# Group-norm prologue reworked: quadrant mask built on chip, normalisation and first-weight splitting moved between engines

A Trainium2 kernel in raw Bass, reviewed for correctness before it was run.

## The reference

~~~python
import numpy as np
import jax
import jax.numpy as jnp
def _softmax(x, axis=-1):
    return jax.nn.softmax(x, axis=axis)
def _gelu(x):
    return jax.nn.gelu(x, approximate=True)
def _silu(x):
    return jax.nn.silu(x)
def _sigmoid(x):
    return jax.nn.sigmoid(x)
def _layernorm(x, axis=-1, eps=1e-05):
    m = jnp.mean(x, axis=axis, keepdims=True)
    v = jnp.var(x, axis=axis, keepdims=True)
    return (x - m) / jnp.sqrt(v + eps)
def _scatter_add(tgt, idx, src, axis=0):
    return tgt.at[idx].add(src)
def _segment_sum(src, seg, n):
    return jax.ops.segment_sum(src, seg, n)
kernel_name = 'mk_conv_preact_d1_conv_nchw128_r4_0f927a'
def setup_inputs(seed: int=0):
    np.random.seed(seed)
    _w = jnp.asarray
    def _rec_inputs():
        import jax
        import jax.numpy as jnp
        _gk = jax.random.key(seed)
        x = -0.0003929 + 0.9999 * jax.random.normal(jax.random.fold_in(_gk, 1), (2, 32, 64, 64), jnp.float32)
        return x
    x = _rec_inputs()
    def _L0_conv_setup():
        import jax, jax.numpy as jnp
        import numpy as np
        from jax import lax
        BN_EPS = 0.001
        BN_S = float(1.0 / np.sqrt(1.0 + BN_EPS))
        DN = ('NCHW', 'OIHW', 'NCHW')
        def conv3(x, w, stride):
            return lax.conv_general_dilated(x, w, (stride, stride), [(1, 1), (1, 1)], dimension_numbers=DN)
        def conv1x1(x, w, stride):
            return lax.conv_general_dilated(x, w, (stride, stride), [(0, 0), (0, 0)], dimension_numbers=DN)
        def deconv2(x, w):
            n, c, h, wd = x.shape
            y = jnp.einsum('nchw,cokl->nohkwl', x, w)
            return y.reshape(n, w.shape[1], 2 * h, 2 * wd)
        def basic_block(x, w1, w2, stride=1, ds=None):
            out = jax.nn.relu(conv3(x, w1, stride) * BN_S)
            out = conv3(out, w2, 1) * BN_S
            identity = conv1x1(x, ds, stride) * BN_S if ds is not None else x
            return jax.nn.relu(out + identity)
        key = jax.random.key(seed)
        ks = jax.random.split(key, 18)
        D = 32
        w33 = lambda k: jax.random.normal(k, (D, D, 3, 3), jnp.float32) * 0.04
        w11 = lambda k: jax.random.normal(k, (D, D, 1, 1), jnp.float32) * 0.12
        wT = lambda k: jax.random.normal(k, (D, D, 2, 2), jnp.float32) * 0.06
        return {'x': jax.random.normal(ks[0], (2, D, 64, 64), jnp.float32), 'e0b0c1': w33(ks[1]), 'e0b0c2': w33(ks[2]), 'e0b1c1': w33(ks[3]), 'e0b1c2': w33(ks[4]), 'e1b0c1': w33(ks[5]), 'e1b0c2': w33(ks[6]), 'e1b0ds': w11(ks[7]), 'e1b1c1': w33(ks[8]), 'e1b1c2': w33(ks[9]), 'e2b0c1': w33(ks[10]), 'e2b0c2': w33(ks[11]), 'e2b0ds': w11(ks[12]), 'e2b1c1': w33(ks[13]), 'e2b1c2': w33(ks[14]), 'dec0w': wT(ks[15]), 'dec1w': wT(ks[16])}
    _L0_conv_all = _L0_conv_setup()
    _L0_conv_in = {k: v for k, v in _L0_conv_all.items() if k in ('e0b0c1', 'e0b0c2', 'e0b1c1', 'e0b1c2', 'e1b0c1', 'e1b0c2', 'e1b0ds', 'e1b1c1', 'e1b1c2', 'e2b0c1', 'e2b0c2', 'e2b0ds', 'e2b1c1', 'e2b1c2', 'dec0w', 'dec1w')}
    del _L0_conv_all
    return {'x': x, 'L0_conv_e0b0c1': _L0_conv_in['e0b0c1'], 'L0_conv_e0b0c2': _L0_conv_in['e0b0c2'], 'L0_conv_e0b1c1': _L0_conv_in['e0b1c1'], 'L0_conv_e0b1c2': _L0_conv_in['e0b1c2'], 'L0_conv_e1b0c1': _L0_conv_in['e1b0c1'], 'L0_conv_e1b0c2': _L0_conv_in['e1b0c2'], 'L0_conv_e1b0ds': _L0_conv_in['e1b0ds'], 'L0_conv_e1b1c1': _L0_conv_in['e1b1c1'], 'L0_conv_e1b1c2': _L0_conv_in['e1b1c2'], 'L0_conv_e2b0c1': _L0_conv_in['e2b0c1'], 'L0_conv_e2b0c2': _L0_conv_in['e2b0c2'], 'L0_conv_e2b0ds': _L0_conv_in['e2b0ds'], 'L0_conv_e2b1c1': _L0_conv_in['e2b1c1'], 'L0_conv_e2b1c2': _L0_conv_in['e2b1c2'], 'L0_conv_dec0w': _L0_conv_in['dec0w'], 'L0_conv_dec1w': _L0_conv_in['dec1w']}
def reference(x, L0_conv_e0b0c1, L0_conv_e0b0c2, L0_conv_e0b1c1, L0_conv_e0b1c2, L0_conv_e1b0c1, L0_conv_e1b0c2, L0_conv_e1b0ds, L0_conv_e1b1c1, L0_conv_e1b1c2, L0_conv_e2b0c1, L0_conv_e2b0c2, L0_conv_e2b0ds, L0_conv_e2b1c1, L0_conv_e2b1c2, L0_conv_dec0w, L0_conv_dec1w):
    import jax
    import jax.numpy as jnp
    def _L0_conv_ref(x, e0b0c1, e0b0c2, e0b1c1, e0b1c2, e1b0c1, e1b0c2, e1b0ds, e1b1c1, e1b1c2, e2b0c1, e2b0c2, e2b0ds, e2b1c1, e2b1c2, dec0w, dec1w):
        import jax, jax.numpy as jnp
        import numpy as np
        from jax import lax
        BN_EPS = 0.001
        BN_S = float(1.0 / np.sqrt(1.0 + BN_EPS))
        DN = ('NCHW', 'OIHW', 'NCHW')
        def conv3(x, w, stride):
            return lax.conv_general_dilated(x, w, (stride, stride), [(1, 1), (1, 1)], dimension_numbers=DN)
        def conv1x1(x, w, stride):
            return lax.conv_general_dilated(x, w, (stride, stride), [(0, 0), (0, 0)], dimension_numbers=DN)
        def deconv2(x, w):
            n, c, h, wd = x.shape
            y = jnp.einsum('nchw,cokl->nohkwl', x, w)
            return y.reshape(n, w.shape[1], 2 * h, 2 * wd)
        def basic_block(x, w1, w2, stride=1, ds=None):
            out = jax.nn.relu(conv3(x, w1, stride) * BN_S)
            out = conv3(out, w2, 1) * BN_S
            identity = conv1x1(x, ds, stride) * BN_S if ds is not None else x
            return jax.nn.relu(out + identity)
        x = basic_block(x, e0b0c1, e0b0c2)
        x = basic_block(x, e0b1c1, e0b1c2)
        f0 = x
        x = basic_block(x, e1b0c1, e1b0c2, stride=2, ds=e1b0ds)
        x = basic_block(x, e1b1c1, e1b1c2)
        f1 = x
        x = basic_block(x, e2b0c1, e2b0c2, stride=2, ds=e2b0ds)
        x = basic_block(x, e2b1c1, e2b1c2)
        x = (jax.nn.relu(deconv2(x, dec0w) * BN_S) + f1) * BN_S
        x = (jax.nn.relu(deconv2(x, dec1w) * BN_S) + f0) * BN_S
        return x
    def _gn(v, G=32, eps=1e-05):
        B_, C_, H_, W_ = v.shape
        g = v.reshape(B_, G, C_ // G, H_, W_)
        m = jnp.mean(g, axis=(2, 3, 4), keepdims=True)
        s = jnp.var(g, axis=(2, 3, 4), keepdims=True)
        return ((g - m) / jnp.sqrt(s + eps)).reshape(v.shape)
    def _ln_c(v, eps=1e-06):
        m = jnp.mean(v, axis=1, keepdims=True)
        s = jnp.var(v, axis=1, keepdims=True)
        return (v - m) / jnp.sqrt(s + eps)
    def _ln_t(v, eps=1e-05):
        m = jnp.mean(v, axis=-1, keepdims=True)
        s = jnp.var(v, axis=-1, keepdims=True)
        return (v - m) / jnp.sqrt(s + eps)
    def _to_tokens(v):
        B_, C_, H_, W_ = v.shape
        return v.reshape(B_, C_, H_ * W_).transpose(0, 2, 1)
    def _from_tokens(t, like):
        B_, C_, H_, W_ = like.shape
        return t.transpose(0, 2, 1).reshape(B_, C_, H_, W_)
    x = x + _L0_conv_ref(_gn(x), L0_conv_e0b0c1, L0_conv_e0b0c2, L0_conv_e0b1c1, L0_conv_e0b1c2, L0_conv_e1b0c1, L0_conv_e1b0c2, L0_conv_e1b0ds, L0_conv_e1b1c1, L0_conv_e1b1c2, L0_conv_e2b0c1, L0_conv_e2b0c2, L0_conv_e2b0ds, L0_conv_e2b1c1, L0_conv_e2b1c2, L0_conv_dec0w, L0_conv_dec1w)
    return x
_drawn_inputs = setup_inputs
def setup_inputs(seed=0):
    import zlib
    import numpy as np
    out = dict(_drawn_inputs(seed))
    spreads = {}
    factors = {'L0_conv_e1b0c1': 3.184,
     'L0_conv_e1b0c2': 2.812,
     'L0_conv_e1b1c1': 4.951,
     'L0_conv_e1b1c2': 4.057,
     'L0_conv_e2b0c1': 8.0,
     'L0_conv_e2b0c2': 8.0,
     'L0_conv_e2b0ds': 8.0,
     'L0_conv_e2b1c1': 8.0,
     'L0_conv_e2b1c2': 8.0,
     'L0_conv_dec0w': 7.486}
    for name, (base, spread) in spreads.items():
        noise = np.random.default_rng([zlib.crc32(name.encode()), seed]).standard_normal(out[name].shape)
        drawn = base * np.exp(spread * noise) if base else spread * noise
        out[name] = jnp.asarray(drawn.astype(out[name].dtype))
    for name, factor in factors.items():
        out[name] = (out[name] * factor).astype(out[name].dtype)
    return out
~~~

## The kernel before

This version passed the check below.

Parts that the change does not touch are left out, as marked.

~~~python
from contextlib import ExitStack
from concourse import mybir
F32 = mybir.dt.float32
F32R = mybir.dt.float32r
BF16 = mybir.dt.bfloat16
ACT = mybir.ActivationFunctionType
ALU = mybir.AluOpType
IMAGES, CH, SIDE = 2, 32, 64
P = 4 * CH
BLOCKS = [SIDE // 2, SIDE // 4, SIDE // 8]
FRONT = [2, 2, 1]
EVEN_ROWS = [f + b + 1 for f, b in zip(FRONT, BLOCKS)]
EVEN_COLS = [38, 22, 12]
ODD_ROWS = [b + 1 for b in BLOCKS]
ODD_COLS = [BLOCKS[0] + 1, BLOCKS[1] + 1, BLOCKS[2] + 2]
FLAT_PITCH = BLOCKS[0] + 1
FLAT = (BLOCKS[0] + 2) * FLAT_PITCH + 2
ODD0_PITCH = 36
PITCH_1 = BLOCKS[1] + 1
FLAT_1 = (BLOCKS[1] + 2) * PITCH_1 + 2
RUN_1 = ODD_ROWS[1] * PITCH_1 + 1
ODD1_PITCH = BLOCKS[1] + 2
BN_SCALE = float(1.0 / (1.0 + 0.001) ** 0.5)
GN_EPS = 1e-5
BANK = 512
BANKS = 8
STATS = 6
STATS_ROWS = [(0, 10), (10, 12), (22, 10)]
VALUES = STATS * len(STATS_ROWS)
NORM_ROWS = [(0, 12), (12, 20)]
WARM_UP = [18, 11]
FILL = 2
LEAD = 1
LAST_ORDER = [(0, 0), (1, 0), (2, 0), (0, 1), (1, 1), (3, 0), (2, 1), (3, 1), (4, 0), (5, 0), (6, 0), (4, 1), (5, 1),
              (7, 0), (6, 1), (7, 1)]
RAW_SLOTS = 4
RELU_SLOTS = 4
WEIGHTS = [
    ("e0b0c1", 4, BN_SCALE), ("e0b0c2", 4, BN_SCALE), ("e0b1c1", 4, BN_SCALE), ("e0b1c2", 4, BN_SCALE),
    ("e1b0c1", 7, BN_SCALE), ("e1b0c2", 4, BN_SCALE), ("e1b0ds", 1, BN_SCALE),
    ("e1b1c1", 4, BN_SCALE), ("e1b1c2", 4, BN_SCALE),
    ("e2b0c1", 7, BN_SCALE), ("e2b0c2", 4, BN_SCALE), ("e2b0ds", 1, BN_SCALE),
    ("e2b1c1", 4, BN_SCALE), ("e2b1c2", 4, BN_SCALE),
    ("dec0w", 4, BN_SCALE), ("dec1w", 4, BN_SCALE ** 3),
]
STAGE_NAMES = [w[0] for w in WEIGHTS if not w[0].endswith("ds")]
STAGE = {name: s for s, name in enumerate(STAGE_NAMES)}
W_INDEX = {name: k for k, (name, _, _) in enumerate(WEIGHTS)}
WHOLE = [(1, 1), (1, 2), (2, 1), (2, 2), (0, 0)]
SIDES = [(0, 0, 2 * CH, 2 * CH, (0, 1)), (0, 2 * CH, 2 * CH, 2 * CH, (0, 2)),
         (1, 0, CH, CH, (1, 0)), (1, CH, 3 * CH, CH, (1, 0)),
         (1, 2 * CH, CH, CH, (2, 0)), (1, 3 * CH, 3 * CH, CH, (2, 0))]
SIDES_BY_ACT = {(1, 0): 2, (1, 1): 2, (2, 0): 3, (2, 1): 2}
class Stage:
# ... lines 55 to 64 left out
STAGES = [
# ... lines 66 to 80 left out
RELU_WIDTH = STAGES[0].rows * ODD_COLS[0] + 1
# ... lines 82 to 91 left out
PIECES = cut_pieces()
# ... lines 93 to 105 left out
def build(nc, x, consts, weights, out):
    ctx = ExitStack()
    with ctx:
        def sb(name, shape, dt=F32):
            return ctx.enter_context(nc.sbuf_tensor(name, shape, dt))
        def sem(name):
            return ctx.enter_context(nc.semaphore(name))
# ... lines 113 to 123 left out
        odd2 = sb("odd2", [P, 2, IMAGES, ODD_ROWS[2], ODD_COLS[2]], F32R)
        corner2 = sb("corner2", [P, 2, IMAGES, BLOCKS[2], BLOCKS[2]], F32R)
        odd1_size, corner1_size = 2 * IMAGES * ODD_ROWS[1] * ODD1_PITCH, 2 * IMAGES * BLOCKS[1] ** 2
        shared = sb("shared", [P, 3 * odd1_size + corner1_size], F32R)
        flat0 = shared[:, 0:2 * IMAGES * FLAT].rearrange("p (h i n) -> p h i n", h=2, i=IMAGES)
        sides_1 = shared[:, 0:4 * IMAGES * RUN_1].rearrange("p (s h i n) -> p s h i n", s=2, h=2, i=IMAGES)
# ... lines 130 to 135 left out
        sides_flat = shared[:, 0:8 * ODD_ROWS[2] * ODD_COLS[2]]
        sides = [None, sides_1, sides_flat.rearrange("p (s h i r c) -> p s h i r c", s=2, h=2, i=IMAGES,
                                                     r=ODD_ROWS[2])]
        up = shared[:, 3 * odd1_size:3 * odd1_size + corner1_size].rearrange("p (h q n) -> p h q n", h=2, q=2)
        inside = [sb(f"inside{v}", [P, IMAGES if v == 2 else 1, ODD_ROWS[v], ODD_COLS[v]]) for v in range(3)]
        zeros = sb("zeros", [P, BANK // 2], BF16)
        relu = sb("relu", [P, RELU_SLOTS, RELU_WIDTH])
        raw = sb("raw", [P, RAW_SLOTS, max(m for _, m, _ in WEIGHTS), P])
        w_sb = [sb(f"w_{n}", [P, 2, m, P], F32R) for n, m, _ in WEIGHTS]
        same_channel = sb("same_channel", [P, P + 4])
        quad_mask = same_channel[:, P:P + 4]
        eye_r = sb("eye_r", [P, P], F32R)
        stats = sb("stats", [P, IMAGES, VALUES])
        moments = sb("moments", [P, IMAGES, 2])
        eps4 = sb("eps4", [P, 2])
        scratch = sb("scratch", [P, IMAGES, 8])
        psum = ctx.enter_context(nc.psum_tensor("psum", [P, BANKS, BANK], F32))
        const_loaded = sem("const_loaded")
        eye_loaded = sem("eye_loaded")
        x_loaded = [[sem(f"x_loaded{i}_{h}") for h in range(len(STATS_ROWS))] for i in range(IMAGES)]
        w_loaded = [sem(f"w_loaded_{n}") for n, _, _ in WEIGHTS]
        zeros_set = sem("zeros_set")
        eye_ready = sem("eye_ready")
        ground_set = sem("ground_set")
        norm_step = sem("norm_step")
        stats_spread = sem("stats_spread")
        stats_summed = sem("stats_summed")
        moments_ready = sem("moments_ready")
        deviation = sem("deviation")
        scale_ready = sem("scale_ready")
        norm_ready = sem("norm_ready")
        norm_hi_first = sem("norm_hi_first")
        norm_hi = sem("norm_hi")
        norm_lo_first = sem("norm_lo_first")
        norm_lo = sem("norm_lo")
        w_hi = sem("w_hi")
        w_scaled = sem("w_scaled")
        w_lo_first = sem("w_lo_first")
        w_lo = sem("w_lo")
        summed = sem("summed")
        relu_ready = sem("relu_ready")
        hi_ready = sem("hi_ready")
        lo_ready = sem("lo_ready")
        lo_kept = sem("lo_kept")
        hi_direct = sem("hi_direct")
        lo_direct = sem("lo_direct")
# ... lines 182 to 186 left out
        corner_ready = sem("corner_ready")
        skip1_ready = sem("skip1_ready")
        skip0_scaled = sem("skip0_scaled")
        skip0_added = sem("skip0_added")
        skip0_ready = sem("skip0_ready")
        result_ready = sem("result_ready")
        stored = sem("stored")
        def wait_w_lo(engine, k):
            if k == 0:
                engine.wait_ge(w_lo_first, 2)
            else:
                engine.wait_ge(w_lo, k)
        def even_inside(level, half, images, row, rows):
            f, b = FRONT[level], BLOCKS[level]
            at = even[level][:, half, images[0]:images[-1] + 1, f + row:f + row + rows, f:f + b]
            return at if len(images) > 1 else at[:, 0]
        def flat_inside(half, images, row, rows):
            start = (row + 1) * FLAT_PITCH + 1
            lines = flat0[:, half, images[0], start:start + rows * FLAT_PITCH]
# ... lines 206 to 217 left out
        def made_by(piece, half):
# ... lines 219 to 225 left out
            return lo_ready if stage.residual is None else lo_kept
        def wait_half(engine, index, half):
            signal = made_by(PIECES[index], half)
            engine.wait_ge(signal, sum(made_by(p, half) is signal for p in PIECES[:index + 1]))
        def wait_relu(engine, index):
            if STAGES[PIECES[index].stage].from_bank:
                wait_half(engine, index, 1)
            else:
                engine.wait_ge(relu_ready, sum(not STAGES[p.stage].from_bank for p in PIECES[:index + 1]))
        def bank_of(piece):
            return psum[:, piece.index % BANKS, :]
# ... lines 237 to 249 left out
        def split_of(piece, half):
# ... lines 251 to 261 left out
            return even_inside(stage.level, half, piece.images, piece.row, piece.rows)
        def up_lo(engine, piece, signal):
            wait_relu(engine, piece.index)
            wait_half(engine, piece.index, 0)
            engine.tensor_tensor(split_of(piece, 1), fp32_of(piece), split_of(piece, 0).bitcast(F32),
                                 ALU.subtract).then_inc(signal, 1)
        def side_copy(level, image, copy):
            side, to, start, count, (sy, sx) = copy
# ... lines 270 to 277 left out
        def corner_copy(level, image, q):
            f, b, i, j = FRONT[level - 1], BLOCKS[level - 1], q // 2, q % 2
            if level == 1:
                first = PITCH_1 + 1
                source = split0[0:CH, :, image, i, j, first:first + BLOCKS[1] * PITCH_1].rearrange(
                    "p h (r c) -> p h r c", c=PITCH_1)[:, :, :, 0:BLOCKS[1]]
            else:
                source = even[level - 1][0:CH, :, image, f + i:f + b:2, f + j:f + b:2]
            return corner[level - 1][CH * q:CH * q + CH, :, image], source.bitcast(F32)
        def source_of_level(level, image):
            return last_piece(STAGE["e0b1c2" if level == 1 else "e1b1c2"], [image], BLOCKS[level - 1] - 1)
        LEVEL0 = [p for p in PIECES if STAGES[p.stage].level == 0 and STAGES[p.stage].kind != "dec1"]
        LAST = [p for p in PIECES if STAGES[p.stage].kind == "dec1"]
        DEC0 = [p for p in PIECES if STAGES[p.stage].kind == "dec0"]
        spare = result[:].rearrange("p n c -> p (n c)")
        scaled = spare[:, 0:4 * P].rearrange("p (m c) -> p m c", m=4)
        eye = spare[:, 4 * P:5 * P]
        spread = spare[:, 5 * P:5 * P + IMAGES * 4 * VALUES].rearrange("p (i q s) -> p i q s", i=IMAGES, q=4)
        block = ctx.enter_context(nc.Block())
        @block.sync
        def _(sp):
            def load_x(image):
                for n, (row, rows) in enumerate(STATS_ROWS):
                    sp.dma_start(x_sb[:, image, row:row + rows, :],
                                 x[:, image, row:row + rows, :]).then_inc(x_loaded[image][n], 16)
            load_x(0)
            sp.dma_start(same_channel[:], consts[:, 0:P + 4]).then_inc(const_loaded, 16)
            for k, (name, products, _) in enumerate(WEIGHTS):
                if k >= RAW_SLOTS:
                    wait_w_lo(sp, k - RAW_SLOTS)
                sp.dma_start(raw[:, k % RAW_SLOTS, 0:products, :], weights[k][:]).then_inc(w_loaded[k], 16)
                if k == 0:
                    load_x(1)
                if k == 1:
                    sp.dma_start(eye, consts[:, P + 4:]).then_inc(eye_loaded, 16)
            stores = [(0, 1), (1, 1), (2, 2), (4, 2), (6, 2)]
            for first, count in stores:
                sp.wait_ge(result_ready, first + count)
                sp.dma_start(out[:, first:first + count], result[:, first:first + count]).then_inc(stored, 16)
            sp.wait_ge(stored, 16 * len(stores))
        @block.gpsimd
        def _(pool):
            first = FLAT_PITCH + 1
            every = flat0.bitcast(F32).rearrange("p h i n -> p (h i) n")
            pool.memset(every[:, :, 0:first], 0.0)
            pool.memset(every[:, :, BLOCKS[0] * FLAT_PITCH + first - 1:], 0.0)
            pool.memset(every[:, :, first - 1 + FLAT_PITCH:BLOCKS[0] * FLAT_PITCH + 1:FLAT_PITCH],
                        0.0).then_inc(zeros_set, 1)
            def ground_1(lines):
                pool.memset(lines[:, :, 0:PITCH_1 + 1], 0.0)
                pool.memset(lines[:, :, (BLOCKS[1] + 1) * PITCH_1:], 0.0)
                pool.memset(lines[:, :, 2 * PITCH_1:(BLOCKS[1] + 1) * PITCH_1:PITCH_1], 0.0).then_inc(zeros_set, 1)
            ground_1(split0[:].bitcast(F32).rearrange("p h i a b n -> p (h i a b) n"))
            for v in (1, 2):
                f, b = FRONT[v], BLOCKS[v]
                maps = even[v][:].bitcast(F32).rearrange("p h i r c -> p (h i) r c")
                pool.memset(maps[:, :, 0:f, :], 0.0)
                pool.memset(maps[:, :, f + b:, :], 0.0)
                pool.memset(maps[:, :, f:f + b, 0:f], 0.0)
                pool.memset(maps[:, :, f:f + b, f + b:], 0.0).then_inc(zeros_set, 1)
            pool.wait_ge(w_scaled, 1)
            pool.wait_ge(w_hi, 1)
            for half in range(2):
                at = slice(2 * half, 2 * half + 2)
                pool.tensor_tensor(w_sb[0][:, 1, at], scaled[:, at], w_sb[0][:, 0, at].bitcast(F32),
                                   ALU.subtract).then_inc(w_lo_first, 1)
            for image in range(IMAGES):
                row, rows = NORM_ROWS[1]
                pool.wait_ge(norm_ready, (image + 1) * len(NORM_ROWS))
                pool.wait_ge(norm_hi, image + 1)
                pool.tensor_tensor(flat_inside(1, [image], row, rows), normed[:, image, row:row + rows, :],
                                   flat_inside(0, [image], row, rows).bitcast(F32),
                                   ALU.subtract).then_inc(norm_lo, 1)
            for piece in LEVEL0:
                if STAGES[piece.stage].residual is None:
                    wait_half(pool, piece.index, 0)
                    pool.tensor_tensor(split_of(piece, 1), fp32_of(piece), split_of(piece, 0).bitcast(F32),
                                       ALU.subtract).then_inc(lo_ready, 1)
            pool.wait_ge(summed, last_piece(STAGE["e0b1c2"], range(IMAGES), BLOCKS[0] - 1) + 1)
            ground_1(flat1.bitcast(F32).rearrange("p h i n -> p (h i) n"))
            for image in range(IMAGES):
                wait_half(pool, last_piece(STAGE["e1b0c1"], [image], 0), 1)
                pool.wait_ge(skip0_scaled, image + 1)
                pool.tensor_tensor(normed[:, image], normed[:, image], x_sb[:, image], ALU.add).then_inc(skip0_added, 1)
            wait_half(pool, source_of_level(2, IMAGES - 1), 1)
            pool.wait_ge(sides_by_dve, 2 * IMAGES)
            for q in range(4):
                i, j = q // 2, q % 2
                hi, lo = [even_inside(1, half, range(IMAGES), 0, BLOCKS[1])[:, :, i::2, j::2].bitcast(F32)
                          for half in range(2)]
                last = pool.tensor_tensor(skip1[:, i, :, j], hi, lo, ALU.add)
            last.then_inc(skip1_ready, 1)
            up_lo(pool, DEC0[1], up_lo_second)
        @block.scalar
        def _(act):
            def weights_hi(k):
                _, products, scale = WEIGHTS[k]
                act.wait_ge(w_loaded[k], 16)
                act.activation(w_sb[k][:, 0], raw[:, k % RAW_SLOTS, 0:products, :], ACT.Copy,
                               scale=scale).then_inc(w_hi, 1)
            def gather_corners(level, image, quadrants=range(4)):
                for q in quadrants:
                    last = act.activation(*corner_copy(level, image, q), ACT.Copy)
                if quadrants[-1] == 3:
                    last.then_inc(corner_ready, 1)
            def gather_sides(level, image):
                wait_half(act, source_of_level(level, image), 1)
                for copy in SIDES[:SIDES_BY_ACT[level, image]]:
                    target, source = side_copy(level, image, copy)
                    last = act.activation(target, source, ACT.Copy)
                last.then_inc(sides_by_act, 1)
            act.wait_ge(ground_set, 1)
            act.activation(scratch[:, 0, 7:8], eps4[:, 0:1], ACT.Sqrt)
            weights_hi(0)
            for image in range(IMAGES):
                act.wait_ge(moments_ready, image + 1)
                act.activation(scratch[:, image, 0:1], moments[:, image, 1:2], ACT.Sqrt,
                               bias=eps4[:, 0:1], scale=4.0).then_inc(deviation, 1)
                if image == 0:
                    act.activation(scaled, raw[:, 0, 0:4, :], ACT.Copy, scale=BN_SCALE).then_inc(w_scaled, 1)
                act.wait_ge(scale_ready, image + 1)
                if image == 0:
                    act.wait_ge(zeros_set, 1)
                row, rows = NORM_ROWS[1]
                act.activation(flat_inside(0, [image], row, rows), x_sb[:, image, row:row + rows, :],
                               ACT.Identity, bias=scratch[:, image, 6:7],
                               scale=scratch[:, image, 5:6]).then_inc(norm_hi, 1)
            act.wait_ge(eye_loaded, 16)
            act.activation(eye_r[:], eye, ACT.Copy).then_inc(eye_ready, 1)
            for piece in LEVEL0:
                wait_relu(act, piece.index)
                if STAGES[piece.stage].name == "e0b1c2":
                    for i in range(2):
                        last = act.activation(planes_inside(0, piece.images[0], i, piece.row // 2, piece.rows // 2),
                                              fp32_of(piece)[:, i::2].rearrange("p r (c b) -> p b r c", b=2), ACT.Relu)
                    last.then_inc(hi_ready, 1)
                else:
                    act.activation(split_of(piece, 0), fp32_of(piece), ACT.Relu).then_inc(hi_ready, 1)
                if piece.index + 1 < len(WEIGHTS):
                    weights_hi(piece.index + 1)
                if piece is LEVEL0[-3]:
                    gather_sides(1, 0)
                if piece is LEVEL0[-2]:
                    gather_corners(1, 0, range(0, 2))
            def scale_skip0(image):
                act.activation(normed[:, image], block0[:, image], ACT.Relu, scale=BN_SCALE).then_inc(skip0_scaled, 1)
            scale_skip0(0)
            gather_sides(1, 1)
# ... lines 426 to 432 left out
            for image in range(IMAGES):
                act.wait_ge(skip0_added, image + 1)
                for q in range(4):
                    for i in range(2):
# ... lines 437 to 440 left out
                last.then_inc(skip0_ready, 1)
            wait_relu(act, DEC0[1].index)
            act.activation(split_of(DEC0[1], 0), fp32_of(DEC0[1]), ACT.Copy).then_inc(up_hi_second, 1)
        @block.vector
        def _(dve):
            steps = [0]
            def step(instruction):
                steps[0] += 1
                instruction.then_inc(norm_step, 1)
                dve.wait_ge(norm_step, steps[0])
            def weights_lo(k):
                _, products, scale = WEIGHTS[k]
                dve.wait_ge(w_hi, k + 1)
                dve.scalar_tensor_tensor(out=w_sb[k][:, 1], in0=raw[:, k % RAW_SLOTS, 0:products, :], scalar=scale,
                                         in1=w_sb[k][:, 0].bitcast(F32), op0=ALU.mult,
                                         op1=ALU.subtract).then_inc(w_lo, 1)
            def norm(image):
                for n, (row, rows) in enumerate(STATS_ROWS):
                    dve.wait_ge(x_loaded[image][n], 16)
                    last = dve.bn_stats(stats[:, image, STATS * n:STATS * (n + 1)], x_sb[:, image, row:row + rows, :])
                step(last)
                if image == 0:
                    dve.wait_ge(const_loaded, 16)
                dve.tensor_tensor(spread[:, image], stats[:, image].unsqueeze(1).to_broadcast([P, 4, VALUES]),
                                  quad_mask.unsqueeze(2).to_broadcast([P, 4, VALUES]),
                                  ALU.mult).then_inc(stats_spread, 1)
                dve.wait_ge(stats_summed, image + 1)
                dve.bn_aggr(moments[:, image], psum[:, BANKS - 1, 0:4 * VALUES]).then_inc(moments_ready, 1)
                mean, s = moments[:, image, 0:1], scratch[:, image]
                dve.wait_ge(moments_ready, image + 1)
                step(dve.tensor_scalar(s[:, 1:2], moments[:, image, 1:2], 4.0, 4.0 * GN_EPS, ALU.mult, ALU.add))
                dve.reciprocal(s[:, 3:4], s[:, 1:2]).then_inc(norm_step, 1)
                steps[0] += 1
                dve.wait_ge(deviation, image + 1)
                step(dve.reciprocal(s[:, 2:3], s[:, 0:1]))
                step(dve.scalar_tensor_tensor(out=s[:, 5:6], in0=s[:, 3:4], scalar=s[:, 0:1], in1=s[:, 2:3],
                                              op0=ALU.mult, op1=ALU.add))
                if image == 0:
                    dve.wait_ge(zeros_set, 1)
                row, rows = NORM_ROWS[0]
                dve.tensor_scalar(flat_inside(0, [image], row, rows), x_sb[:, image, row:row + rows, :], mean,
                                  s[:, 5:6], ALU.subtract, ALU.mult).then_inc(norm_hi_first, 1)
                dve.tensor_scalar(s[:, 6:7], s[:, 5:6], mean, -1.0, ALU.mult, ALU.mult).then_inc(scale_ready, 1)
                for n, (row, rows) in enumerate(NORM_ROWS):
                    dve.tensor_scalar(normed[:, image, row:row + rows, :], x_sb[:, image, row:row + rows, :], mean,
                                      s[:, 5:6], ALU.subtract, ALU.mult).then_inc(norm_ready, 1)
                    if n == 0:
                        dve.wait_ge(norm_ready, image * len(NORM_ROWS) + 1)
                        dve.wait_ge(norm_hi_first, image + 1)
                        dve.tensor_tensor(flat_inside(1, [image], row, rows), normed[:, image, row:row + rows, :],
                                          flat_inside(0, [image], row, rows).bitcast(F32),
                                          ALU.subtract).then_inc(norm_lo_first, 1)
            dve.memset(zeros[:], 0.0)
            dve.memset(eps4[:], 4.0 * GN_EPS).then_inc(ground_set, 1)
            def masks(levels):
                for v in levels:
                    last = dve.memset(inside[v][:], 1.0)
                step(last)
                for v in levels:
                    b = BLOCKS[v]
                    for m in range(IMAGES if v == 2 else 1):
# ... lines 502 to 506 left out
                        for i in range(2):
                            dve.memset(mask[64 * i:64 * i + 32, 1 - i:b + 1 - i, 0:1], 0.0)
                            last = dve.memset(mask[64 * i + 32:64 * i + 64, 1 - i:b + 1 - i, b:b + 1], 0.0)
                step(last)
            def side_copies(level, image, first, count):
                for copy in SIDES[first:first + count]:
                    last = dve.tensor_copy(*side_copy(level, image, copy))
                if first + count == len(SIDES):
                    last.then_inc(sides_by_dve, 1)
            masks([0])
            norm(0)
            norm(1)
            masks([1, 2])
            for piece in PIECES[:DEC0[0].index]:
                stage = STAGES[piece.stage]
                image, rows = piece.images[0], slice(piece.row, piece.row + piece.rows)
                dve.wait_ge(summed, piece.index + 1)
                sums = blocks_in(bank_of(piece), piece)
                if stage.residual is None and not stage.from_bank and piece.index >= RELU_SLOTS:
                    before = PIECES[piece.index - RELU_SLOTS]
                    wait_half(dve, before.index, 1)
                if stage.kind in ("odd", "down"):
                    mask = inside[stage.level][:] if len(piece.images) > 1 else inside[stage.level][:, 0, rows, :]
                for target, signal in ([(split_of(piece, 0), hi_direct)] if stage.direct else []) + \
                        ([] if stage.from_bank else [(fp32_of(piece), relu_ready)]):
                    if stage.kind in ("odd", "down"):
                        last = dve.scalar_tensor_tensor(out=target, in0=sums, scalar=0.0, in1=mask,
                                                        op0=ALU.max, op1=ALU.mult)
                    elif stage.residual == "normed":
                        last = dve.tensor_tensor(target, normed[:, image, rows, :], sums, ALU.add)
                    elif stage.residual == "block0":
                        last = dve.scalar_tensor_tensor(out=target, in0=block0[:, image, rows, :], scalar=0.0,
                                                        in1=sums, op0=ALU.max, op1=ALU.add)
                    else:
                        last = dve.tensor_scalar(target, sums, 0.0, None, ALU.max)
                    last.then_inc(signal, 1)
                if 0 < piece.index < len(WEIGHTS):
                    weights_lo(piece.index)
                if piece is LEVEL0[-2]:
                    wait_half(dve, LEVEL0[-3].index, 1)
                    side_copies(1, 0, 2, 2)
                if stage.direct:
# ... lines 549 to 552 left out
                    if stage.from_bank:
                        for one in range(len(piece.images)) if len(piece.images) > 1 else [slice(None)]:
                            last = dve.scalar_tensor_tensor(out=lo[:, one], in0=sums[:, one], scalar=0.0,
                                                            in1=hi[:, one], op0=ALU.max, op1=ALU.subtract)
                        last.then_inc(lo_direct, 1)
                    else:
                        dve.tensor_tensor(lo, fp32_of(piece), hi, ALU.subtract).then_inc(lo_direct, 1)
                elif stage.residual is not None:
                    wait_half(dve, piece.index, 0)
# ... lines 562 to 569 left out
                    else:
                        dve.scalar_tensor_tensor(out=split_of(piece, 1), in0=fp32_of(piece), scalar=0.0,
                                                 in1=split_of(piece, 0).bitcast(F32), op0=ALU.max,
                                                 op1=ALU.subtract).then_inc(lo_kept, 1)
                if piece is LEVEL0[-2]:
                    side_copies(1, 0, 4, 2)
# ... lines 576 to 600 left out
        def _(pe):
            def products(target, terms, first=True, final=True, skip=False):
                for n, (w, moving) in enumerate(terms):
                    last = pe.matmul(target, w, moving, start=(first and n == 0),
                                     stop=(final and n == len(terms) - 1), skip_group_check=skip)
                return last
            def wait_source(piece, half):
                last = last_row_read(piece)
                if piece.stage == 0:
                    second = last >= NORM_ROWS[1][0]
                    pe.wait_ge(norm_lo_first if half else norm_hi_first, piece.images[0] + 1)
                    if second:
                        pe.wait_ge(norm_lo if half else norm_hi, piece.images[0] + 1)
                else:
                    wait_half(pe, last_piece(piece.stage - 1, piece.images, last), half)
            def sum_stats(image):
                pe.wait_ge(stats_spread, image + 1)
                pe.matmul(psum[:, BANKS - 1, 0:4 * VALUES], same_channel[:, 0:P],
                          spread[:, image].rearrange("p q s -> p (q s)"),
                          start=True, stop=True).then_inc(stats_summed, 1)
            def warm_up(count, bank=BANKS - 2):
                for _ in range(count):
                    pe.matmul(psum[:, bank, 0:256], zeros[:, 0:P], zeros[:, 0:256], start=True, stop=True)
            pe.wait_ge(ground_set, 1)
            warm_up(WARM_UP[0])
            sum_stats(0)
            warm_up(WARM_UP[1])
            pe.wait_ge(zeros_set, 1)
            for piece in PIECES[:DEC0[0].index]:
                stage = STAGES[piece.stage]
                k = W_INDEX[stage.name]
                w = w_sb[k]
                images, level = piece.images, stage.level
                at = slice(images[0], images[-1] + 1)
                if piece.index >= BANKS:
                    wait_relu(pe, piece.index - BANKS)
                if piece.stage == STAGE["e1b0c1"]:
                    pe.wait_ge(zeros_set, 4)
                if piece.stage == STAGE["e1b1c1"]:
                    pe.wait_ge(zeros_set, 5)
                target = blocks_in(bank_of(piece), piece)
                flat_columns = piece.rows * FLAT_PITCH + piece.rows * FLAT_PITCH % 2
# ... lines 643 to 674 left out
                else:
                    source, origin, stride, shifts, cols = even[level - 1], FRONT[level - 1] - 2, 2, 3, ODD_COLS[level]
                def moving(half, s):
                    if stage.name == "e1b0c1":
                        sy, sx = s // shifts, s % shifts
# ... lines 680 to 691 left out
                    return blocks if len(images) > 1 else blocks[:, 0]
                pe.wait_ge(w_hi, k + 1)
                if level == 2 and stage.kind != "down":
                    wait_relu(pe, piece.index + 1 - BANKS)
                    warm_up(FILL, (piece.index + 1) % BANKS)
                if stage.kind == "down":
# ... lines 698 to 707 left out
                    else:
                        wait_source(piece, 0)
                        wait_w_lo(pe, k)
                        products(target, [(w[:, part, n], m) for part in range(2) for n, m in enumerate(whole[0])],
                                 final=False)
                    wait_source(piece, 1)
                    products(target, [(w[:, 0, n], m) for n, m in enumerate(whole[1])], first=False, final=False,
                             skip=level == 2)
                    pe.wait_ge(sides_by_act, (level - 1) * IMAGES + images[-1] + 1)
                    pe.wait_ge(sides_by_dve, (level - 1) * IMAGES + images[-1] + 1)
                    terms = []
                    for side in range(2):
                        hi, lo = [sides[level][:, side, half, at] for half in range(2)]
                        if len(images) == 1:
                            hi, lo = hi[:, 0], lo[:, 0]
                        n = len(WHOLE) + side
                        terms += [(w[:, 0, n], hi), (w[:, 1, n], hi), (w[:, 0, n], lo)]
                    products(target, terms, first=False, skip=level == 2).then_inc(summed, 1)
                    continue
                wait_source(piece, 0)
                products(target, [(w[:, 0, s], moving(0, s)) for s in range(shifts ** 2)],
                         first=not started, final=False)
                if piece.index == 0:
                    pe.wait_ge(w_lo_first, 1)
                    products(target, [(w[:, 1, s], moving(0, s)) for s in range(2)], first=False, final=False)
                    pe.wait_ge(w_lo_first, 2)
                    products(target, [(w[:, 1, s], moving(0, s)) for s in range(2, 4)], first=False, final=False)
                else:
                    wait_w_lo(pe, k)
                    products(target, [(w[:, 1, s], moving(0, s)) for s in range(shifts ** 2)],
                             first=False, final=False)
                if piece.index == 1:
                    sum_stats(1)
                wait_source(piece, 1)
                last = products(target, [(w[:, 0, s], moving(1, s)) for s in range(shifts ** 2)],
                                first=False, final=not shortcut_last)
                if shortcut_last:
                    pe.wait_ge(*corners)
                    last = products(target, terms, first=False)
                last.then_inc(summed, 1)
            w = w_sb[W_INDEX["dec0w"]]
            hi, lo = [even_inside(2, half, range(IMAGES), 0, BLOCKS[2]) for half in range(2)]
            groups = [(piece, j) for piece in DEC0 for j in range(2)]
# ... lines 751 to 755 left out
            wait_source(DEC0[0], 0)
            for n in range(len(groups) + LEAD):
                if n < len(groups):
                    piece, j = groups[n]
# ... lines 760 to 778 left out
            for n, half in LAST_ORDER:
# ... lines 780 to 785 left out
                else:
                    products(bank_of(piece)[:, 0:256], [(w[:, 0, q], source)], first=False).then_inc(summed, 1)
def blocks_of(image_map):
    n, c, h, w = image_map.shape
# ... lines 790 to 820 left out
def kernel(**inputs):
# ... lines 822 to 843 left out
    ap = {n: nc.dram_tensor(n, a.shape, F32, kind="ExternalInput").ap() for n, a in arrays.items()}
    out = nc.dram_tensor("out", (P, 8, IMAGES * 2 * 64), F32, kind="ExternalOutput").ap()
# ... lines 846 to 850 left out
~~~

## The change

The change shortens the path from the input load to the first convolution. ScalarE now writes the `normed` map, VectorE produces the low half of the first weights directly from `raw`, and GpSimd handles only the lower normalisation rows, in two pieces so that TensorE can start on the first. The BN factor of `e0b0c1` is folded into `e0b0c2`, so the first weights need no scaled copy. The four-column quadrant mask is made on VectorE with memsets, so the statistics spread no longer waits for the constants DMA.

~~~diff
--- before.py
+++ after.py
@@ -27,17 +27,18 @@
 STATS = 6
 STATS_ROWS = [(0, 10), (10, 12), (22, 10)]
 VALUES = STATS * len(STATS_ROWS)
 NORM_ROWS = [(0, 12), (12, 20)]
-WARM_UP = [18, 11]
+LOW_ROWS = [(12, 11), (23, 9)]
+WARM_UP = [22, 14]
 FILL = 2
 LEAD = 1
 LAST_ORDER = [(0, 0), (1, 0), (2, 0), (0, 1), (1, 1), (3, 0), (2, 1), (3, 1), (4, 0), (5, 0), (6, 0), (4, 1), (5, 1),
               (7, 0), (6, 1), (7, 1)]
 RAW_SLOTS = 4
 RELU_SLOTS = 4
 WEIGHTS = [
-    ("e0b0c1", 4, BN_SCALE), ("e0b0c2", 4, BN_SCALE), ("e0b1c1", 4, BN_SCALE), ("e0b1c2", 4, BN_SCALE),
+    ("e0b0c1", 4, 1.0), ("e0b0c2", 4, BN_SCALE ** 2), ("e0b1c1", 4, BN_SCALE), ("e0b1c2", 4, BN_SCALE),
     ("e1b0c1", 7, BN_SCALE), ("e1b0c2", 4, BN_SCALE), ("e1b0ds", 1, BN_SCALE),
     ("e1b1c1", 4, BN_SCALE), ("e1b1c2", 4, BN_SCALE),
     ("e2b0c1", 7, BN_SCALE), ("e2b0c2", 4, BN_SCALE), ("e2b0ds", 1, BN_SCALE),
     ("e2b1c1", 4, BN_SCALE), ("e2b1c2", 4, BN_SCALE),
@@ -141,10 +142,10 @@
         zeros = sb("zeros", [P, BANK // 2], BF16)
         relu = sb("relu", [P, RELU_SLOTS, RELU_WIDTH])
         raw = sb("raw", [P, RAW_SLOTS, max(m for _, m, _ in WEIGHTS), P])
         w_sb = [sb(f"w_{n}", [P, 2, m, P], F32R) for n, m, _ in WEIGHTS]
-        same_channel = sb("same_channel", [P, P + 4])
-        quad_mask = same_channel[:, P:P + 4]
+        same_channel = sb("same_channel", [P, P])
+        quad_mask = sb("quad_mask", [P, 4])[:]
         eye_r = sb("eye_r", [P, P], F32R)
         stats = sb("stats", [P, IMAGES, VALUES])
         moments = sb("moments", [P, IMAGES, 2])
         eps4 = sb("eps4", [P, 2])
@@ -162,15 +163,15 @@
         stats_summed = sem("stats_summed")
         moments_ready = sem("moments_ready")
         deviation = sem("deviation")
         scale_ready = sem("scale_ready")
+        norm_ready_first = sem("norm_ready_first")
         norm_ready = sem("norm_ready")
         norm_hi_first = sem("norm_hi_first")
         norm_hi = sem("norm_hi")
         norm_lo_first = sem("norm_lo_first")
         norm_lo = sem("norm_lo")
         w_hi = sem("w_hi")
-        w_scaled = sem("w_scaled")
         w_lo_first = sem("w_lo_first")
         w_lo = sem("w_lo")
         summed = sem("summed")
         relu_ready = sem("relu_ready")
@@ -192,9 +193,9 @@
         result_ready = sem("result_ready")
         stored = sem("stored")
         def wait_w_lo(engine, k):
             if k == 0:
-                engine.wait_ge(w_lo_first, 2)
+                engine.wait_ge(w_lo_first, 1)
             else:
                 engine.wait_ge(w_lo, k)
         def even_inside(level, half, images, row, rows):
             f, b = FRONT[level], BLOCKS[level]
@@ -289,9 +290,8 @@
         LEVEL0 = [p for p in PIECES if STAGES[p.stage].level == 0 and STAGES[p.stage].kind != "dec1"]
         LAST = [p for p in PIECES if STAGES[p.stage].kind == "dec1"]
         DEC0 = [p for p in PIECES if STAGES[p.stage].kind == "dec0"]
         spare = result[:].rearrange("p n c -> p (n c)")
-        scaled = spare[:, 0:4 * P].rearrange("p (m c) -> p m c", m=4)
         eye = spare[:, 4 * P:5 * P]
         spread = spare[:, 5 * P:5 * P + IMAGES * 4 * VALUES].rearrange("p (i q s) -> p i q s", i=IMAGES, q=4)
         block = ctx.enter_context(nc.Block())
         @block.sync
@@ -300,9 +300,9 @@
                 for n, (row, rows) in enumerate(STATS_ROWS):
                     sp.dma_start(x_sb[:, image, row:row + rows, :],
                                  x[:, image, row:row + rows, :]).then_inc(x_loaded[image][n], 16)
             load_x(0)
-            sp.dma_start(same_channel[:], consts[:, 0:P + 4]).then_inc(const_loaded, 16)
+            sp.dma_start(same_channel[:], consts[:, 0:P]).then_inc(const_loaded, 16)
             for k, (name, products, _) in enumerate(WEIGHTS):
                 if k >= RAW_SLOTS:
                     wait_w_lo(sp, k - RAW_SLOTS)
                 sp.dma_start(raw[:, k % RAW_SLOTS, 0:products, :], weights[k][:]).then_inc(w_loaded[k], 16)
@@ -334,21 +334,15 @@
                 pool.memset(maps[:, :, 0:f, :], 0.0)
                 pool.memset(maps[:, :, f + b:, :], 0.0)
                 pool.memset(maps[:, :, f:f + b, 0:f], 0.0)
                 pool.memset(maps[:, :, f:f + b, f + b:], 0.0).then_inc(zeros_set, 1)
-            pool.wait_ge(w_scaled, 1)
-            pool.wait_ge(w_hi, 1)
-            for half in range(2):
-                at = slice(2 * half, 2 * half + 2)
-                pool.tensor_tensor(w_sb[0][:, 1, at], scaled[:, at], w_sb[0][:, 0, at].bitcast(F32),
-                                   ALU.subtract).then_inc(w_lo_first, 1)
             for image in range(IMAGES):
-                row, rows = NORM_ROWS[1]
-                pool.wait_ge(norm_ready, (image + 1) * len(NORM_ROWS))
+                pool.wait_ge(norm_ready, image + 1)
                 pool.wait_ge(norm_hi, image + 1)
-                pool.tensor_tensor(flat_inside(1, [image], row, rows), normed[:, image, row:row + rows, :],
-                                   flat_inside(0, [image], row, rows).bitcast(F32),
-                                   ALU.subtract).then_inc(norm_lo, 1)
+                for row, rows in LOW_ROWS:
+                    pool.tensor_tensor(flat_inside(1, [image], row, rows), normed[:, image, row:row + rows, :],
+                                       flat_inside(0, [image], row, rows).bitcast(F32),
+                                       ALU.subtract).then_inc(norm_lo, 1)
             for piece in LEVEL0:
                 if STAGES[piece.stage].residual is None:
                     wait_half(pool, piece.index, 0)
                     pool.tensor_tensor(split_of(piece, 1), fp32_of(piece), split_of(piece, 0).bitcast(F32),
@@ -387,22 +381,27 @@
                     last = act.activation(target, source, ACT.Copy)
                 last.then_inc(sides_by_act, 1)
             act.wait_ge(ground_set, 1)
             act.activation(scratch[:, 0, 7:8], eps4[:, 0:1], ACT.Sqrt)
-            weights_hi(0)
             for image in range(IMAGES):
                 act.wait_ge(moments_ready, image + 1)
                 act.activation(scratch[:, image, 0:1], moments[:, image, 1:2], ACT.Sqrt,
                                bias=eps4[:, 0:1], scale=4.0).then_inc(deviation, 1)
                 if image == 0:
-                    act.activation(scaled, raw[:, 0, 0:4, :], ACT.Copy, scale=BN_SCALE).then_inc(w_scaled, 1)
+                    weights_hi(0)
+                    act.wait_ge(zeros_set, 1)
                 act.wait_ge(scale_ready, image + 1)
-                if image == 0:
-                    act.wait_ge(zeros_set, 1)
+                row, rows = NORM_ROWS[0]
+                act.activation(normed[:, image, row:row + rows, :], x_sb[:, image, row:row + rows, :],
+                               ACT.Identity, bias=scratch[:, image, 6:7],
+                               scale=scratch[:, image, 5:6]).then_inc(norm_ready_first, 1)
                 row, rows = NORM_ROWS[1]
                 act.activation(flat_inside(0, [image], row, rows), x_sb[:, image, row:row + rows, :],
                                ACT.Identity, bias=scratch[:, image, 6:7],
                                scale=scratch[:, image, 5:6]).then_inc(norm_hi, 1)
+                act.activation(normed[:, image, row:row + rows, :], x_sb[:, image, row:row + rows, :],
+                               ACT.Identity, bias=scratch[:, image, 6:7],
+                               scale=scratch[:, image, 5:6]).then_inc(norm_ready, 1)
             act.wait_ge(eye_loaded, 16)
             act.activation(eye_r[:], eye, ACT.Copy).then_inc(eye_ready, 1)
             for piece in LEVEL0:
                 wait_relu(act, piece.index)
@@ -458,10 +457,8 @@
                 for n, (row, rows) in enumerate(STATS_ROWS):
                     dve.wait_ge(x_loaded[image][n], 16)
                     last = dve.bn_stats(stats[:, image, STATS * n:STATS * (n + 1)], x_sb[:, image, row:row + rows, :])
                 step(last)
-                if image == 0:
-                    dve.wait_ge(const_loaded, 16)
                 dve.tensor_tensor(spread[:, image], stats[:, image].unsqueeze(1).to_broadcast([P, 4, VALUES]),
                                   quad_mask.unsqueeze(2).to_broadcast([P, 4, VALUES]),
                                   ALU.mult).then_inc(stats_spread, 1)
                 dve.wait_ge(stats_summed, image + 1)
@@ -480,17 +477,17 @@
                 row, rows = NORM_ROWS[0]
                 dve.tensor_scalar(flat_inside(0, [image], row, rows), x_sb[:, image, row:row + rows, :], mean,
                                   s[:, 5:6], ALU.subtract, ALU.mult).then_inc(norm_hi_first, 1)
                 dve.tensor_scalar(s[:, 6:7], s[:, 5:6], mean, -1.0, ALU.mult, ALU.mult).then_inc(scale_ready, 1)
-                for n, (row, rows) in enumerate(NORM_ROWS):
-                    dve.tensor_scalar(normed[:, image, row:row + rows, :], x_sb[:, image, row:row + rows, :], mean,
-                                      s[:, 5:6], ALU.subtract, ALU.mult).then_inc(norm_ready, 1)
-                    if n == 0:
-                        dve.wait_ge(norm_ready, image * len(NORM_ROWS) + 1)
-                        dve.wait_ge(norm_hi_first, image + 1)
-                        dve.tensor_tensor(flat_inside(1, [image], row, rows), normed[:, image, row:row + rows, :],
-                                          flat_inside(0, [image], row, rows).bitcast(F32),
-                                          ALU.subtract).then_inc(norm_lo_first, 1)
+                if image == 0:
+                    dve.wait_ge(w_hi, 1)
+                    dve.tensor_tensor(w_sb[0][:, 1], raw[:, 0, 0:4, :], w_sb[0][:, 0].bitcast(F32),
+                                      ALU.subtract).then_inc(w_lo_first, 1)
+                dve.wait_ge(norm_ready_first, image + 1)
+                dve.wait_ge(norm_hi_first, image + 1)
+                dve.tensor_tensor(flat_inside(1, [image], row, rows), normed[:, image, row:row + rows, :],
+                                  flat_inside(0, [image], row, rows).bitcast(F32),
+                                  ALU.subtract).then_inc(norm_lo_first, 1)
             dve.memset(zeros[:], 0.0)
             dve.memset(eps4[:], 4.0 * GN_EPS).then_inc(ground_set, 1)
             def masks(levels):
                 for v in levels:
@@ -513,8 +510,11 @@
                     last = dve.tensor_copy(*side_copy(level, image, copy))
                 if first + count == len(SIDES):
                     last.then_inc(sides_by_dve, 1)
             masks([0])
+            for q in range(4):
+                last = dve.memset(quad_mask[CH * q:CH * q + CH, q:q + 1], 1.0)
+            step(last)
             norm(0)
             norm(1)
             masks([1, 2])
             for piece in PIECES[:DEC0[0].index]:
@@ -532,8 +532,9 @@
                     if stage.kind in ("odd", "down"):
                         last = dve.scalar_tensor_tensor(out=target, in0=sums, scalar=0.0, in1=mask,
                                                         op0=ALU.max, op1=ALU.mult)
                     elif stage.residual == "normed":
+                        dve.wait_ge(norm_ready, image + 1)
                         last = dve.tensor_tensor(target, normed[:, image, rows, :], sums, ALU.add)
                     elif stage.residual == "block0":
                         last = dve.scalar_tensor_tensor(out=target, in0=block0[:, image, rows, :], scalar=0.0,
                                                         in1=sums, op0=ALU.max, op1=ALU.add)
@@ -608,14 +609,17 @@
                 last = last_row_read(piece)
                 if piece.stage == 0:
                     second = last >= NORM_ROWS[1][0]
                     pe.wait_ge(norm_lo_first if half else norm_hi_first, piece.images[0] + 1)
-                    if second:
-                        pe.wait_ge(norm_lo if half else norm_hi, piece.images[0] + 1)
+                    if second and half:
+                        pe.wait_ge(norm_lo, 2 * piece.images[0] + (1 if last < sum(LOW_ROWS[0]) else 2))
+                    elif second:
+                        pe.wait_ge(norm_hi, piece.images[0] + 1)
                 else:
                     wait_half(pe, last_piece(piece.stage - 1, piece.images, last), half)
             def sum_stats(image):
                 pe.wait_ge(stats_spread, image + 1)
+                pe.wait_ge(const_loaded, 16)
                 pe.matmul(psum[:, BANKS - 1, 0:4 * VALUES], same_channel[:, 0:P],
                           spread[:, image].rearrange("p q s -> p (q s)"),
                           start=True, stop=True).then_inc(stats_summed, 1)
             def warm_up(count, bank=BANKS - 2):
@@ -726,17 +730,10 @@
                     continue
                 wait_source(piece, 0)
                 products(target, [(w[:, 0, s], moving(0, s)) for s in range(shifts ** 2)],
                          first=not started, final=False)
-                if piece.index == 0:
-                    pe.wait_ge(w_lo_first, 1)
-                    products(target, [(w[:, 1, s], moving(0, s)) for s in range(2)], first=False, final=False)
-                    pe.wait_ge(w_lo_first, 2)
-                    products(target, [(w[:, 1, s], moving(0, s)) for s in range(2, 4)], first=False, final=False)
-                else:
-                    wait_w_lo(pe, k)
-                    products(target, [(w[:, 1, s], moving(0, s)) for s in range(shifts ** 2)],
-                             first=False, final=False)
+                wait_w_lo(pe, k)
+                products(target, [(w[:, 1, s], moving(0, s)) for s in range(shifts ** 2)], first=False, final=False)
                 if piece.index == 1:
                     sum_stats(1)
                 wait_source(piece, 1)
                 last = products(target, [(w[:, 0, s], moving(1, s)) for s in range(shifts ** 2)],
~~~

## The check

The check is the build for the chip, then a run in the instruction-level simulator with its race detector on. The run must end, and the outputs must be finite and agree with the reference within bounds. The ways it can end:

A. it passes
B. a data race: two accesses to the same memory (SBUF, PSUM or DRAM) that nothing orders, a PSUM bank conflict among them
C. a semaphore race: a wait that different increments can meet, or an increment or clear that is not ordered with a wait and can change what the wait sees
D. deadlock or hang: instructions wait on each other for ever, whether the build finds the cycle, the simulator stops, or the run times out
E. NaN or inf turns up in an output or on the way
F. wrong values: finite, but they differ from the reference by more than the check allows
G. a read of memory that was never written or still holds another tile's data, or an access out of bounds
H. the build refuses the kernel: no space, an operand or instruction that the hardware rules do not allow, or a check of the builder such as low-precision accumulation
I. the chip stops the program with an error

## The review, before the run

**Least trusted: `quad_mask`.** Before, it was `same_channel[:, P:P + 4]`, and `consts[:, 0:P + 4]` filled all four columns. It is now a separate allocation, `sb("quad_mask", [P, 4])[:]`, and the DMA covers only `consts[:, 0:P]`.

Its only writer in the new version is `dve.memset(quad_mask[CH * q:CH * q + CH, q:q + 1], 1.0)` for q = 0..3.
- q = 0 writes partitions 0–31 of column 0, q = 1 writes partitions 32–63 of column 1, and so on.
- That is 128 of 512 elements. Every partition has three columns that nothing writes.
- The allocation is new, so any other writer would have to go through the name `quad_mask`. None does. `masks([0])` fills `inside`, and the `zeros` and `eps4` memsets target other tensors.

The reader uses all four columns: `quad_mask.unsqueeze(2).to_broadcast([P, 4, VALUES])` multiplied by the statistics into `spread`. The 384 unwritten elements are NaN in the simulator.
- Three quarters of each row of `spread` becomes NaN.
- `sum_stats(0)` contracts over all 128 partitions. Every output column then contains NaN terms, because each column of the mask has unwritten rows. A zero in `same_channel` does not help, since 0 × NaN is NaN.
- `bn_aggr` passes NaN into `moments`, then into the deviation, the scale, `flat0` and the output.

Ordering cannot cure this. `step(last)` makes VectorE wait for the memsets, but it orders only the ones. A zero memset of the whole mask before the loop is missing.

**Other places checked**
- Constants: `same_channel` is now read only by TensorE, and `pe.wait_ge(const_loaded, 16)` sits in `sum_stats`. The eye still loads from `P + 4:`, so dropping the four columns shifts nothing.
- First weights: ACT runs `weights_hi(0)` after `w_loaded[0]`. VectorE waits `w_hi` 1, then subtracts from `raw[:, 0, 0:4, :]`, correct because the scale is 1.0. `wait_w_lo` for k = 0 now expects 1, matching one increment. The reuse of raw slot 0 waits for it too.
- BN folding: positive scaling commutes with the ReLU, so 1.0 followed by `BN_SCALE ** 2` equals the old pair.
- `normed`: ACT writes rows 0–11 (`norm_ready_first`) and rows 12–31 (`norm_ready`), once each per image. VectorE's low half waits `norm_ready_first` and `norm_hi_first`. GpSimd waits `norm_ready` and `norm_hi`. The residual add has a new `dve.wait_ge(norm_ready, image + 1)`, and ACT's in-order writes cover the first rows.
- `norm_lo`: two increments per image, four in total. TensorE waits for `2 * image + 1` or `+ 2`, and image 0's pair precedes image 1's. With 11-row pieces, the one-element overrun of the second piece reaches row 22 column 0, inside `LOW_ROWS[0]` (rows 12–22).
- `flat0` borders: ACT waits `zeros_set` 1 before its writes, and VectorE keeps its own wait.
- Deadlock: VectorE in `norm(0)` waits on `w_hi`, which ACT issues after `deviation` and before it needs `scale_ready`. VectorE signals `scale_ready` before that wait. `sum_stats(1)` needs only `norm(1)`'s start, which follows image 0's low half. No cycle.
- Space: removing `scaled` frees nothing and the mask adds 16 bytes per partition.
- Numerics: rows 0–11 take the high half from VectorE and `normed` from ACT. The low half absorbs their rounding difference.

The fault is certain on the page. The doubt is whether the simulator names the unwritten read or reports the NaN it becomes. Because unwritten memory is filled with NaN, a non-finite value at the spread multiply or just after is slightly the likelier report.

A 0.03, B 0.02, C 0.01, D 0.01, E 0.50, F 0.01, G 0.40, H 0.01, I 0.01

Forecast: E

## The result

The version read memory that it had not written, or went out of bounds.

~~~text
RuntimeError: Attempt to read data for sbuf tensor quad_mask (id: 42) accessed memory that's partially uninitialized
~~~

## The repair

A later version passed the same check. Against the failing version:

~~~diff
--- before.py
+++ after.py
@@ -482,18 +482,19 @@
                     dve.wait_ge(w_hi, 1)
                     dve.tensor_tensor(w_sb[0][:, 1], raw[:, 0, 0:4, :], w_sb[0][:, 0].bitcast(F32),
                                       ALU.subtract).then_inc(w_lo_first, 1)
                 dve.wait_ge(norm_ready_first, image + 1)
                 dve.wait_ge(norm_hi_first, image + 1)
                 dve.tensor_tensor(flat_inside(1, [image], row, rows), normed[:, image, row:row + rows, :],
                                   flat_inside(0, [image], row, rows).bitcast(F32),
                                   ALU.subtract).then_inc(norm_lo_first, 1)
             dve.memset(zeros[:], 0.0)
+            dve.memset(quad_mask, 0.0)
             dve.memset(eps4[:], 4.0 * GN_EPS).then_inc(ground_set, 1)
             def masks(levels):
                 for v in levels:
                     last = dve.memset(inside[v][:], 1.0)
                 step(last)
                 for v in levels:
                     b = BLOCKS[v]
                     for m in range(IMAGES if v == 2 else 1):
                         mask = inside[v][:, m]
~~~

## Why

The change turned `quad_mask` from a view of a loaded tensor into an allocation of its own, and it initialised only part of it.

**Before.** The mask was `same_channel[:, P:P + 4]`. The DMA `sp.dma_start(same_channel[:], consts[:, 0:P + 4])` wrote all four columns on all 128 partitions. VectorE waited `const_loaded` 16 before it read them.

**After.** The mask is `sb("quad_mask", [P, 4])[:]`, and the DMA covers only `consts[:, 0:P]`. The only shown writes to the new tensor are the four trips of `dve.memset(quad_mask[CH * q:CH * q + CH, q:q + 1], 1.0)`.
- With `CH` = 32, q = 0 writes column 0 on partitions 0–31, and q = 3 writes column 3 on partitions 96–127.
- Each trip writes 32 elements, 128 in all, out of 128 × 4 = 512.
- The other 384 elements, three in every partition, are never written. The zeros that used to arrive with the constants have no source any more.

**The read.** In `norm`, the statistics spread multiplies `stats` by `quad_mask.unsqueeze(2).to_broadcast([P, 4, VALUES])`. That operand covers all four columns on all partitions. Its first execution in VectorE order is in `norm(0)`, after the mask memsets, their `step(last)` and the three `bn_stats`.

The tool reports that a read of `quad_mask` "accessed memory that's partially uninitialized". "Partially" fits one written column and three unwritten ones per partition. The run stopped at the read, so no NaN had a chance to reach an output.

Waiting does not help. `step(last)` makes VectorE wait for the ones, but the missing bytes have no writer to wait for. Removing `dve.wait_ge(const_loaded, 16)` from `norm` is not the fault either: in the lines shown VectorE no longer reads anything that this DMA fills, and TensorE, which does, has its own wait in `sum_stats`.

**The repair.** It adds one line, `dve.memset(quad_mask, 0.0)`, between the memsets of `zeros` and `eps4`. It writes all 512 elements on the engine that later writes the ones. Between the two stands `masks([0])`, whose `step(last)` calls wait on later VectorE instructions. The ones then land on top of the zeros, and the read finds 512 written values.

This cures the fault and does more than silence the check. Zero is the value the mask needs outside its quadrant: any other fill would let a partition's statistics into the groups of columns of other quadrants before `sum_stats` sums over partitions. The repaired version passed the same check, comparison with the reference included.

The repair's other printed lines are context. Nothing else in the change was altered, so the moved normalisation, the folded BN factors, `LOW_ROWS` and the new semaphore counts all passed as they stood.

**Not settled.** The message names the tensor but not the instruction. That the spread multiply was the reader follows from its being the only shown read of `quad_mask`; some lines are left out. What the four columns of `consts` held is left out too, though the passing run agrees with ones on the diagonal blocks and zeros elsewhere.

## On a chip

By the code, a chip would multiply the statistics by whatever bytes lay in the 384 unwritten elements, so the group-norm mean and variance would in general be wrong unless those bytes happened to read as zero. No skill page says what unwritten SBUF holds, and no run on a chip is shown.

## The review in hindsight

The review named the cause exactly and gave the missing line, "A zero memset of the whole mask before the loop is missing", which is what the repair adds. The deciding step was counting written elements against the reader's access pattern: 128 of 512.

It chose E instead of G. The step that went wrong was "a non-finite value at the spread multiply or just after is slightly the likelier report". It held it slightly likelier that the read would be let through and the resulting NaN reported, and gave G 0.40. The unwritten bytes are a direct operand of the spread multiply, so the read comes before any NaN result is computed. A check on initialised memory therefore has the first chance to stop the run, and it did.

There is also a small slip under space: "the mask adds 16 bytes per partition" leaves out that `same_channel` lost the same four fp32 columns, so the declared sizes add up to the same. This did not affect the forecast.

## What to carry to other kernels

When a tensor that was loaded whole is replaced by one built on chip, count the elements its new writes cover and compare them with the access pattern of every reader. Memsets that place only the non-zero values of a mask leave the zeros unwritten, and a semaphore wait cannot supply them. Clear the whole tensor first, and check that the ones are ordered after the clear and the read after both, also when all three run on one engine. When forecasting the failure, remember that a check on uninitialised reads can stop the run at the read, before any NaN is produced.
